# Prologue software-pipelined across steps (next step's mixing and features brought forward), with the low half of w1 moved to the vector engine and the step orders rewritten

A Trainium2 kernel in raw Bass, reviewed for correctness before it was run.

## The reference

~~~python
import numpy as np
import jax
import jax.numpy as jnp
def _softmax(x, axis=-1):
    return jax.nn.softmax(x, axis=axis)
def _gelu(x):
    return jax.nn.gelu(x, approximate=True)
def _silu(x):
    return jax.nn.silu(x)
def _sigmoid(x):
    return jax.nn.sigmoid(x)
def _layernorm(x, axis=-1, eps=1e-05):
    m = jnp.mean(x, axis=axis, keepdims=True)
    v = jnp.var(x, axis=axis, keepdims=True)
    return (x - m) / jnp.sqrt(v + eps)
def _scatter_add(tgt, idx, src, axis=0):
    return tgt.at[idx].add(src)
def _segment_sum(src, seg, n):
    return jax.ops.segment_sum(src, seg, n)
kernel_name = 'mk_vit_tower_d1_tok_img768_r4_7cfedf'
def setup_inputs(seed: int=0):
    np.random.seed(seed)
    _w = jnp.asarray
    def _rec_inputs():
        import jax
        import jax.numpy as jnp
        _rk = jax.random.key(seed)
        x = -0.000147625 + 0.999875 * jax.random.normal(jax.random.fold_in(_rk, 1), (64, 12, 224, 224), jnp.float32)
        return x
    x = _rec_inputs()
    def _L0_tok_setup():
        import jax, jax.numpy as jnp
        import numpy as np
        IMG = 224
        PATCH = 16
        EMBED = 192
        C = 12
        B = 64
        key = jax.random.key(seed)
        k1, k2 = jax.random.split(key)
        x = jax.random.normal(k1, (B, C, IMG, IMG), dtype=jnp.float32)
        channel_weights = jax.random.normal(k2, (C, EMBED), dtype=jnp.float32)
        return {'x': x, 'channel_weights': channel_weights}
    _L0_tok_all = _L0_tok_setup()
    _L0_tok_in = {k: v for k, v in _L0_tok_all.items() if k in ('channel_weights',)}
    del _L0_tok_all
    def _L0_attn_setup():
        import jax, jax.numpy as jnp
        import numpy as np
        import math
        DIM = 192
        NUM_HEADS = 12
        HEAD_DIM = DIM // NUM_HEADS
        ORDER = 2
        SCALE = HEAD_DIM ** (-0.5)
        key = jax.random.key(seed)
        ks = jax.random.split(key, 5)
        B, N, C = (8, 256, DIM)
        x = jax.random.normal(ks[0], (B, N, C), dtype=jnp.float32)
        w_qkv = jax.random.normal(ks[1], (C, 3 * C), dtype=jnp.float32) * C ** (-0.5)
        w_proj = jax.random.normal(ks[2], (C, C), dtype=jnp.float32) * C ** (-0.5)
        b_proj = jax.random.normal(ks[3], (C,), dtype=jnp.float32) * 0.02
        return {'x': x, 'w_qkv': w_qkv, 'w_proj': w_proj, 'b_proj': b_proj}
    _L0_attn_all = _L0_attn_setup()
    _L0_attn_in = {k: v for k, v in _L0_attn_all.items() if k in ('w_qkv', 'w_proj', 'b_proj')}
    del _L0_attn_all
    def _L0_ffn_setup():
        import jax, jax.numpy as jnp
        import numpy as np
        E, C, F, K = (8, 192, 768, 2)
        key = jax.random.key(seed)
        k0, k1, k2, k3 = jax.random.split(key, 4)
        B, T = (8, 512)
        return {'x': jax.random.normal(k0, (B, T, C), jnp.float32), 'router_w': jax.random.normal(k1, (E, C), jnp.float32) * 0.02, 'w1': jax.random.normal(k2, (E, C, F), jnp.float32) * 0.02, 'b1': jnp.zeros((E, F), jnp.float32), 'w2': jax.random.normal(k3, (E, F, C), jnp.float32) * 0.02, 'b2': jnp.zeros((E, C), jnp.float32)}
    _L0_ffn_all = _L0_ffn_setup()
    _L0_ffn_in = {k: v for k, v in _L0_ffn_all.items() if k in ('router_w', 'w1', 'b1', 'w2', 'b2')}
    del _L0_ffn_all
    return {'x': x, 'L0_tok_channel_weights': _L0_tok_in['channel_weights'], 'L0_attn_w_qkv': _L0_attn_in['w_qkv'], 'L0_attn_w_proj': _L0_attn_in['w_proj'], 'L0_attn_b_proj': _L0_attn_in['b_proj'], 'L0_ffn_router_w': _L0_ffn_in['router_w'], 'L0_ffn_w1': _L0_ffn_in['w1'], 'L0_ffn_b1': _L0_ffn_in['b1'], 'L0_ffn_w2': _L0_ffn_in['w2'], 'L0_ffn_b2': _L0_ffn_in['b2']}
def reference(x, L0_tok_channel_weights, L0_attn_w_qkv, L0_attn_w_proj, L0_attn_b_proj, L0_ffn_router_w, L0_ffn_w1, L0_ffn_b1, L0_ffn_w2, L0_ffn_b2):
    import jax
    import jax.numpy as jnp
    def _L0_tok_ref(x, channel_weights):
        import jax, jax.numpy as jnp
        import numpy as np
        IMG = 224
        PATCH = 16
        EMBED = 192
        C = 12
        B = 64
        Bb, Cc, H, W = x.shape
        K = PATCH
        n = H // K
        pooled = x.reshape(Bb, Cc, n, K, n, K).sum(axis=(3, 5))
        out = jnp.einsum('bcij,ce->bije', pooled, channel_weights)
        return out.reshape(Bb, n * n, EMBED)
    def _L0_attn_ref(x, w_qkv, w_proj, b_proj):
        import jax, jax.numpy as jnp
        import numpy as np
        import math
        DIM = 192
        NUM_HEADS = 12
        HEAD_DIM = DIM // NUM_HEADS
        ORDER = 2
        SCALE = HEAD_DIM ** (-0.5)
        B, N, C = x.shape
        H, Dh = (NUM_HEADS, HEAD_DIM)
        qkv = (x @ w_qkv).reshape(B, N, 3, H, Dh)
        qkv = jnp.transpose(qkv, (2, 0, 3, 1, 4))
        q, k, v = (qkv[0], qkv[1], qkv[2])
        q = q * SCALE
        qk = jnp.einsum('bhnd,bhmd->bhnm', q, k)
        attn = jnp.ones_like(qk)
        x_power = qk
        for i in range(1, ORDER + 1):
            attn = attn + x_power / math.factorial(i)
            if i < ORDER:
                x_power = x_power * qk
        attn = jax.nn.relu(attn)
        attn = attn / jnp.sum(attn, axis=-1, keepdims=True)
        out = jnp.einsum('bhnm,bhmd->bhnd', attn, v)
        out = jnp.transpose(out, (0, 2, 1, 3)).reshape(B, N, C)
        return out @ w_proj + b_proj
    def _L0_ffn_ref(x, router_w, w1, b1, w2, b2):
        import jax, jax.numpy as jnp
        import numpy as np
        E, C, F, K = (8, 192, 768, 2)
        B, T, Cc = x.shape
        flat = x.reshape(-1, Cc)
        logits = flat @ router_w.T
        probs = jax.nn.softmax(logits.astype(jnp.float32), axis=-1)
        top_w, top_i = jax.lax.top_k(probs, K)
        top_w = (top_w / top_w.sum(-1, keepdims=True)).astype(x.dtype)
        out = jnp.zeros_like(flat)
        for e in range(E):
            w_e = jnp.sum(top_w * (top_i == e), axis=-1)[:, None]
            h = jax.nn.gelu(flat @ w1[e] + b1[e], approximate=False)
            out = out + w_e * (h @ w2[e] + b2[e])
        return out.reshape(B, T, Cc)
    h = _L0_tok_ref(x, L0_tok_channel_weights)
    h = h + _L0_attn_ref(_layernorm(h, axis=-1), L0_attn_w_qkv, L0_attn_w_proj, L0_attn_b_proj)
    h = h + _L0_ffn_ref(_layernorm(h, axis=-1), L0_ffn_router_w, L0_ffn_w1, L0_ffn_b1, L0_ffn_w2, L0_ffn_b2)
    return h
_drawn_inputs = setup_inputs
def setup_inputs(seed=0):
    import zlib
    import numpy as np
    out = dict(_drawn_inputs(seed))
    spreads = {'L0_ffn_b1': (0.0, 0.8), 'L0_ffn_b2': (0.0, 2.0)}
    factors = {'L0_attn_w_qkv': 8.0,
     'L0_attn_w_proj': 8.0,
     'L0_attn_b_proj': 172.344,
     'L0_ffn_router_w': 8.0,
     'L0_ffn_w1': 8.0,
     'L0_ffn_w2': 8.0}
    for name, (base, spread) in spreads.items():
        noise = np.random.default_rng([zlib.crc32(name.encode()), seed]).standard_normal(out[name].shape)
        drawn = base * np.exp(spread * noise) if base else spread * noise
        out[name] = jnp.asarray(drawn.astype(out[name].dtype))
    for name, factor in factors.items():
        out[name] = (out[name] * factor).astype(out[name].dtype)
    return out
~~~

## The kernel before

This version passed the check below.

Parts that the change does not touch are left out, as marked.

~~~python
from contextlib import ExitStack
import numpy as np
import concourse.bass as bass
from concourse import mybir
ALU = mybir.AluOpType
ACT = mybir.ActivationFunctionType
F32 = mybir.dt.float32
F32R = mybir.dt.float32r
BF16 = mybir.dt.bfloat16
I32 = mybir.dt.int32
U32 = mybir.dt.uint32
AX = mybir.AxisListType
B, C, IMG, PATCH = 64, 12, 224, 16
G = IMG // PATCH
NTOK = G * G
E = 192
HEADS, HD = 12, 16
NE, FF = 8, 768
EPS = 1e-5
IPS = 4
STEPS = B // IPS
TOK = NTOK // 2
NT = 2 * IPS
EIGHTH = PATCH * PATCH // 8
GROUPS = IPS * C // 16
NSUM = GROUPS * NTOK
U = C + 1
NF = U * (U + 1) // 2
FOFF = [sum(U - a for a in range(i)) for i in range(U)]
HV = HD + 1
NV = HEADS * HV
ATT = E + U
KA = (ATT + 1) // 2
KB = ATT - KA
RES = E + NE
ROW = E + NE + 1
T = 512
TP = T // 128
MC = FF // 128
KH = E // 2
KB1 = E - 128
HF = FF // 2
FB = 5
TOKENS = B * NTOK
CAP = TOKENS + T
IDLE = NE * CAP
CHUNKS = 14
XSLOTS = 7
HALVES = 2
SUMS = NSUM // (CHUNKS * HALVES)
TILES_PER_STEP = 3
PRO = 4
WIDE = 4
MIDDLE = (STEPS - PRO + WIDE) * TILES_PER_STEP
SURE = (STEPS - PRO + 2) * TILES_PER_STEP
TU = TP // 2
TAIL = 3
TILES = MIDDLE + TAIL * TILES_PER_STEP
# ... lines 59 to 68 left out
_C = {}
_W = 0
# ... lines 71 to 76 left out
CONSTS = _W
def constants():
# ... lines 79 to 85 left out
    put("spread", np.tile(np.eye(C), (1, IPS)), C)
# ... lines 87 to 102 left out
    wv[0, :, HD] = 1
    put("wvinit", wv, U)
    put("iota", np.tile(np.arange(NE), (128, 1)), 128)
    put("base", np.tile(np.arange(NE) * CAP, (128, 1)), 128)
    t = np.arange(NT)
    put("ids", (t % IPS) * NTOK + (t // IPS) * TOK + np.arange(TOK)[:, None], TOK)
    put("tri", np.arange(TOK)[:, None] < np.where(np.arange(128) < TOK, np.arange(128), 0), TOK)
    pad = np.arange(TOKENS, TOKENS + T, dtype=np.int32).reshape(128, TP)
    return c, pad
STEP_ALONE = """S1 S2 P P S3 P P P P P P P P P P P S4 S5 P P P P S6.0 S6.1 S6.2 S6.3 S7.0 P P S7.1 S8.0 S8.1 S8.2 P S8.3 P
    S10 R V.0 V.1 V.2 P V.3 P P S11 P S9 Q0 Q1 P P Q2 P Q3""".split()
ORDER = [
    """S1 P P L J M2 S2 P N0 N1 N2 X0 M3 W0 N3 P P X1 P S3 S4 P I M4 M5 W1 P P Y N4 S5 N5""".split(),
    """M0 M1 M2 X0 S6.0 P S6.1 N0 N1 S6.2 P M3 X1 N2 P N3 W0 P S6.3 S7.0 <A S7.1 P P S8.0 L M4 M5 J S8.1 P P W1 P P""".split(),
    """M0 S8.2 S8.3 S10 R <A P <N4 <N5 <Y M1 M2 <I W0 V.0 S11 N0 P X0 M3 V.1 S9 N1 V.2 N2 Q0 P V.3 X1 W1 M4 Q1 Q2 P
       Q3 L P I P M5""".split(),
    """M0 <A <Y <N3 <N4 <N5 <J P P P M1""".split(),
]
LAST = """P S1 S2 S3 P P P P P P P P P S4 S5 P P P G0 S6.0 S6.1 S6.2 S6.3 S7.0 P S7.1 P G4 P P S8.0 S8.1 S8.2 S8.3 S10
    R V.0 V.1 V.2 P V.3 P P P S11 P G2 G1 S9 Q0 P Q1 Q2 Q3 P G3 P P P P""".split()
TAIL_ORDER = [
    """N0 M2 X0 W0 M3 X1 L J N1 M4 M5 W1""".split(),
    """M0 M1 <N2 <Y M2 <N3 <N4 <N5 <I N0 N1 X0 M3 L X1 N2 J M4 I W0 W1 M5 <A N3 N4 N5""".split(),
    """M0 <Y <A M1 M2 X0 W0 N0 M3 X1 N1 M4 M5 N2 L J A N3 N4 I W1 N5 Y""".split(),
    """M0 M1""".split(),
]
PARTS = CHUNKS * HALVES
assert STEP_ALONE.count("P") == sum(o.count("P") for o in ORDER) == LAST.count("P") == PARTS
def vit_layer(nc, x, cw, w_qkv, w_proj, b_proj, router, w1, b1, w2, b2, consts, padids, out):
    rows_d = nc.dram_tensor("rows_d", [IDLE + T, ROW], F32, kind="Internal").ap()
    b2_d = nc.dram_tensor("b2_d", [NE, 3, E], BF16, kind="Internal").ap()
    with ExitStack() as ctx:
        def sb(name, shape, dt=F32):
            return ctx.enter_context(nc.sbuf_tensor(name, shape, dt))
        def sem(name):
            return ctx.enter_context(nc.semaphore(name))
        ps = ctx.enter_context(nc.psum_tensor("ps", [128, 8, 512], F32))
        cst = sb("cst", [128, CONSTS])
        tri = sb("tri", [TOK, 128], BF16)
        ones = sb("ones", [128, 128], BF16)
        mix = cst[0:IPS * C, _C["mixinit"][0]:_C["mixinit"][0] + 2 * IPS * C]
        small = sb("small", [C, 4])
# ... lines 145 to 244 left out
        SETUP = {
# ... lines 246 to 277 left out
        s_xt, s_xa, s_xd = sem("rows_turned"), sem("xT_by_act"), sem("xT_by_dve")
        s_w1h, s_w1l = sem("w1_high_ready"), sem("w1_low_ready")
        s_h, s_hT = sem("hidden_ready"), sem("hidden_gelu")
        s_n, s_y, s_ys = sem("chunk_added"), sem("y_ready"), sem("y_scaled")
        s_gate = sem("gate_ready")
        s_avail = sem("lists_counted")
        s_waits = sem("waits_passed")
        s_ends = sem("list_ends_ready")
        NUMB, TURN, RESB = (1, 2, 0, 1), (2, 0, 1, 2), (0, 1, 2, 0)
        USES = ("M0", "M1", "M2", "X0", "M3", "X1", "M4", "M5")
        def bank(b, name):
            return 3 + (len(USES) * b + USES.index(name)) % 3
        in_tail = [False]
        at_end = [False]
        def groups(j):
            if isinstance(j, int):
                return TP if j < MIDDLE else TU
            return TU if in_tail[0] else TP
        def ybank(g, b, n):
            return 6 + n // 2 if g == TP else (0, 6, 7)[b % 3]
        def yout(g, b, n):
            return ps[:, ybank(g, b, n), (n % 2) * E:(n % 2 + 1) * E]
        def adds_before(j):
            if groups(j) == TP:
                return j * (16 * TP) + 16 * TP
            return (j - MIDDLE) * (16 * TU) + 16 * TP * (MIDDLE + 1)
        def factors(h):
            return ps[0:NF, 3 + h % FB, 0:4 * NF].rearrange("p (a b f) -> p b a f", a=2, b=2)
        now = [0, -1]
        def loads_to(ahead, each):
            return (now[0] + (now[1] + ahead) // TILES_PER_STEP) * each + each
        wv3 = const("wvinit", U).rearrange("p (h v) -> p h v", h=HEADS)
        outv = out[0:TOKENS].rearrange("(b h p) e -> b p h e", h=2, p=TOK)
        def tiles_do(eng, handlers, s=None, i=None, with_tiles=True, with_step=True, pooling=True, last=False):
            part = 0
            lists = [LAST if last else STEP_ALONE]
            if with_tiles:
                lists = TAIL_ORDER if at_end[0] else ORDER
            for b, names in enumerate(lists):
                for name in names:
                    before = name[0] == "<"
                    if name[before] in "LJKMWXNYAI":
                        if with_tiles and name[before] in handlers:
                            now[:] = [i, b - before]
                            handlers[name[before]](i * TILES_PER_STEP + b - before, (b - before) % 3,
                                                   *([int(name[before + 1:])] if name[before + 1:] else []))
                    elif name[0] == "P":
                        if with_step and pooling and "P" in handlers:
                            handlers["P"](s, part)
                        part += 1
                    elif with_step:
                        stage, quarter = (name.split(".") + [""])[0:2] if name[0] != "Q" else ("Q", name[1:])
                        if stage in handlers:
                            handlers[stage](s, *([int(quarter)] if quarter else []))
        def schedule(eng, handlers, before_tail=None):
            tiles_do(eng, handlers, s=0, with_tiles=False)
            with eng.Fori(1, PRO - 1) as s:
                tiles_do(eng, handlers, s=s, with_tiles=False)
            tiles_do(eng, handlers, s=PRO - 1, with_tiles=False, last=True)
            with eng.Fori(PRO, STEPS - 1) as s:
# ... lines 338 to 349 left out
        def after_first(s):
            return not isinstance(s, int) or s > 0
        def later(stage):
            return lambda s, *a: stage(s, *a) if after_first(s) else None
        def wait_first(eng, signal, value):
# ... lines 355 to 358 left out
        def _(sp):
# ... lines 360 to 378 left out
            for k in range(CHUNKS):
                sp.wait_ge(s_pooled, HALVES * (k + 1))
                load_chunk((k + XSLOTS) // CHUNKS, (k + XSLOTS) % CHUNKS)
            set_wait(sp, "pool", "pad")
            sp.dma_start(rows_d[IDLE:IDLE + T].rearrange("(p n) c -> p n c", n=TP), pad[:]).then_inc(d_pad, 16)
            sp.dma_start(out[TOKENS:TOKENS + T].rearrange("(p n) c -> p n c", n=TP),
# ... lines 385 to 389 left out
            def P(s, p):
                k = p // HALVES + XSLOTS
                if p % HALVES == HALVES - 1 and (k < CHUNKS or steps_left[0]):
                    sp.wait_ge(s_pooled, s * PARTS + PARTS + p + 1)
                    load_chunk(s + 1 + k // CHUNKS, k % CHUNKS)
            def load_rows(j, buf, listed, first=False):
                wait_first(sp, s_pick, j + 1)
                row = sp.value_load(seli[0:1, buf, 1:2], min_val=0, max_val=IDLE)
# ... lines 398 to 403 left out
                sp.dma_start(xr[:, buf, 0:g], rows_d[bass.ds(row, 128 * g)]
                             .rearrange("(p n) c -> p n c", n=g)).then_inc(d_rows[buf], 16)
            def load_w1(j, buf, first=False):
                e = sp.value_load(seli[0:1, buf, 0:1], min_val=0, max_val=NE - 1)
                if not first:
                    wait_first(sp, s_w1l, 2 * j - 3)
                    wait_first(sp, s_hT, j * MC - 2 * MC + 2)
                for q, landed in enumerate((d_w1[buf], d_late[buf])):
# ... lines 412 to 422 left out
            def J(j, b):
                load_w1(j + 2, (b + 2) % 3)
            def S10(s):
                if isinstance(s, int) and s < PRO - 1:
                    for e in range(s * NE // (PRO - 1), (s + 1) * NE // (PRO - 1)):
                        sp.dma_start(w2a[:, e].rearrange("p m f -> p (m f)"), w2[e]).then_inc(d_w2, 16)
                sp.wait_ge(s_h1, s * IPS + IPS)
                for hf in range(2):
                    sp.dma_start(outv[bass.ds(s * IPS, IPS), :, hf].rearrange("b p e -> p b e"),
                                 h1s[:, hf * IPS:(hf + 1) * IPS, 0:E]).then_inc(d_h1, 16)
            def G4(s):
                for j in range(2):
                    load_rows(j, j, PRO - 1, first=True)
# ... lines 436 to 467 left out
        def _(pool):
# ... lines 469 to 476 left out
            given("pool", "fills", nc.gpsimd.memset(rstd1[:], 1.0))
            pool.wait_ge(d_w, 16 * 7)
            set_wait(pool, "pool", "zeros")
            given("pool", "pad", nc.gpsimd.tensor_copy(pad[:, :, ROW - 1:ROW].bitcast(I32), padi[:].unsqueeze(2)))
            def Q(s, q):
                if q == 0:
                    wait_first(pool, s_norm, s * 4 + 4)
                    wait_first(pool, s_slots, s + 1)
                for t in (2 * q, 2 * q + 1):
                    for k in range(2):
                        pool.indirect_dma_start(
                            rows_d, bass.IndirectOffsetOnAxis(ap=sloti[:, k * NT + t:k * NT + t + 1], axis=0),
                            rows[:, t, :], None).then_inc(d_scat, 16)
            def A(j, b):
                g = groups(j)
                pool.wait_ge(d_add, adds_before(j))
                pool.sem_inc(s_free, 1)
                pool.wait_ge(s_idx, j + 1)
                wait_first(pool, s_ys, j * TP + 2 * TP)
                for n in range(g):
                    pool.indirect_dma_start(
                        out, bass.IndirectOffsetOnAxis(ap=ridx[:, b, n:n + 1], axis=0),
                        ys[:, b, n, :], None, compute_op=ALU.add).then_inc(d_add, 16)
            def W(j, b, q):
                if at_end[0]:
                    return
                nb = (b + 1) % 3
                cols = slice(q * FF // 2, (q + 1) * FF // 2)
                pool.wait_ge(s_w1h, j * 2 + 3 + q)
                nc.gpsimd.tensor_tensor(w1l[:, :, cols], w1r[:, nb, q], w1h[:, :, cols].bitcast(F32),
                                        ALU.subtract).then_inc(s_w1l, 1)
            def G0(s):
                wait_first(pool, d_pad, 32)
                for n in range(TP):
                    pool.indirect_dma_start(
                        out, bass.IndirectOffsetOnAxis(ap=padi[:, n:n + 1], axis=0),
                        pad[:, n, 0:E], None, compute_op=ALU.add).then_inc(d_add, 16)
            def G1(s):
                W(-1, -1, 0)
                W(-1, -1, 1)
            schedule(pool, {"Q": Q, "A": A, "W": W, "G0": G0, "G1": G1})
        @block.scalar
        def _(act):
            copy = nc.scalar.copy
            act.sem_inc(s_ys, TP)
            act.sem_inc(s_hT, 2)
            set_wait(act, "pe", "turned_res")
            turned = ps[0:KH, 1, 0:4 * KA].rearrange("p (a k) -> p a k", a=4)
            copy(resT[:, 0:2, :], turned[:, 0:2, :])
            given("act", "resT", copy(resT[:, 2:4, 0:KB], turned[:, 2:4, 0:KB]))
# ... lines 527 to 532 left out
            given("act", "qk", copy(qk[:].rearrange("p a h u -> p (a h u)"), ps[0:HD, 5, 0:2 * HEADS * U]))
            def S3(s):
                act.wait_ge(s_g, s + 1)
                copy(gts[:].rearrange("p i f -> p (i f)"), ps[0:U, 0, 0:IPS * NF]).then_inc(s_gts, 1)
                act.wait_ge(s_phT, s + 1)
                copy(phiT[:].rearrange("p (a b) -> p a b", a=2), ps[0:NF, 1:3, 0:IPS * TOK]).then_inc(s_phTs, 1)
            def S4(s):
                act.wait_ge(s_gw, s + 1)
                copy(gws[:].rearrange("p (a b) v -> p a (b v)", a=2), ps[0:NF, 0:2, 0:2 * NV]).then_inc(s_gws, 1)
            def S5(s):
                act.wait_ge(s_u, s + 1)
                hh = HEADS // 2
                w = hh * IPS * HV
                copy(us[:, 0:hh].rearrange("p h i v -> p (h i v)"), ps[0:NF, 2, 0:w])
                copy(us[:, hh:HEADS].rearrange("p h i v -> p (h i v)"), ps[0:NF, 0, 0:w]).then_inc(s_us, 1)
            def S7(s, g):
                act.wait_ge(s_turn, s * 4 + 2 * g + 1)
                copy(attA[:, g * IPS * TOK:(g + 1) * IPS * TOK],
                     ps[0:KA, TURN[2 * g], 0:IPS * TOK]).then_inc(s_tA, 1)
            def S8(s, q):
                if q == 0:
                    if after_first(s):
                        act.wait_ge(d_h1, s * 32)
                act.wait_ge(s_res, s * 4 + q + 1)
                copy(h1s[:, 2 * q:2 * q + 2, :],
                     ps[0:TOK, RESB[q], 0:2 * RES].rearrange("p (a r) -> p a r", a=2)).then_inc(s_h1, 1)
            def V(s, q):
                if q == 0:
# ... lines 561 to 568 left out
            def M(j, b, m):
# ... lines 570 to 574 left out
                nc.scalar.activation(hid[:, m % 3, 0:128 * g], ps[:, bank(b, f"M{m}"), 0:128 * g], ACT.Gelu,
                                     bias=b1s[:, b, m:m + 1]).then_inc(s_hT, 1)
            def W(j, b, q, first=False):
                nb = (b + 1) % 3
                cols = slice(q * FF // 2, (q + 1) * FF // 2)
# ... lines 580 to 586 left out
            def X(j, b, q):
# ... lines 588 to 590 left out
                if q == 0:
                    copy(xh[:, nb, 0:128 * g], ps[:, bank(b, "X0"), 0:128 * g]).then_inc(s_xa, 1)
                else:
                    copy(xb[KB1:128, nb, 0:128 * g], ps[KB1:128, bank(b, "X1"), 0:128 * g]).then_inc(s_xa, 1)
            def Y(j, b):
                act.wait_ge(s_gate, j + 1)
                act.wait_ge(s_free, j + 1)
                g = groups(j)
                for i in range(g):
# ... lines 600 to 603 left out
                    nc.scalar.activation(ys[:, b, i, :], yout(g, b, i), ACT.Copy,
                                         scale=gate[:, b, i:i + 1]).then_inc(s_ys, TP // g)
            def G1(s):
                now[:] = [0, -1]
                W(-1, -1, 0, first=True)
                W(-1, -1, 1, first=True)
            def G2(s):
                now[:] = [0, -1]
                X(-1, -1, 0)
# ... lines 613 to 631 left out
        def _(pe):
# ... lines 633 to 643 left out
            given("pe", "turned", last)
            set_wait(pe, "pool", "fills")
            set_wait(pe, "dve", "cwT")
            for hf in range(2):
# ... lines 648 to 686 left out
            given("pe", "amat", last)
            def S1(s):
                pe.wait_ge(s_pooled, s * PARTS + PARTS)
                for hf in range(2):
# ... lines 691 to 694 left out
                last.then_inc(s_mix, 1)
            def S3(s):
                pe.wait_ge(s_phi, s + 1)
                for i in range(IPS):
# ... lines 699 to 705 left out
                last.then_inc(s_phT, 1)
            def S4(s):
                pe.wait_ge(s_gts, s + 1)
                pe.wait_ge(s_phTs, s + 1)
# ... lines 710 to 712 left out
                last.then_inc(s_gw, 1)
            def S5(s):
                pe.wait_ge(s_gws, s + 1)
                for h in range(HEADS):
# ... lines 717 to 720 left out
                last.then_inc(s_u, 1)
            def S6(s, q):
                if q == 0:
                    pe.wait_ge(s_us, s + 1)
                elif q == 3:
                    pe.wait_ge(s_att, s * 4 + 1)
                for t in (2 * q, 2 * q + 1):
                    last = mm(ps[0:TOK, NUMB[q], (t % 2) * NV:(t % 2 + 1) * NV],
                              phiT[:, t * TOK:(t + 1) * TOK], us[:, :, t % IPS, :], start=True, stop=True)
                    if t % 2:
                        last.then_inc(s_num, 1)
            def S7(s, g):
                for c in range(2):
                    k, w, o = 2 * g + c, (KA, KB)[c], (0, KA)[c]
# ... lines 735 to 739 left out
                    last.then_inc(s_turn, 1)
            def S8(s, q):
                pe.wait_ge(s_tA, s * 2 + (1, 2, 2, 2)[q])
                pe.wait_ge(s_tB, s * 2 + (1, 1, 2, 2)[q])
                if q == 3:
                    pe.wait_ge(s_h1, s * 4 + 1)
                for t in (2 * q, 2 * q + 1):
                    o = ps[0:TOK, RESB[q], (t % 2) * RES:(t % 2 + 1) * RES]
                    mm(o, attA[:, t * TOK:(t + 1) * TOK], resA[:], start=True, stop=False)
                    last = mm(o, attB[:, t * TOK:(t + 1) * TOK], resB[:], start=False, stop=True)
                last.then_inc(s_res, 1)
            def S9(s):
                pe.wait_ge(s_mask, s + 1)
                w = (NT + 1) * NE
                mm(ps[:, 2, 0:w], tri[:], mask[:], start=True, stop=False)
                for k in range(1, NT + 1):
                    last = mm(ps[:, 2, k * NE:w], ones[0:TOK], mask[:, 0:w - k * NE], start=False, stop=k == NT)
                last.then_inc(s_rank, 1)
            def M(j, b, m):
                if m % 3 == 0:
                    pe.wait_ge(s_w1l, j * 2 + 1 + m // 3)
                if m == 0:
                    pe.wait_ge(s_xd, j * 2 + 2)
                elif m == 4:
                    pe.wait_ge(s_xd, j * 2 + 3)
                else:
                    pe.wait_ge(s_hT, j * MC + {1: 1, 2: 2, 3: 4, 5: 6}[m])
                g = groups(j)
# ... lines 768 to 773 left out
                last.then_inc(s_h, 1)
            def X(j, b, q, first=False):
                nb = (b + 1) % 3
                if q == 0:
# ... lines 778 to 784 left out
            def N(j, b, m):
# ... lines 786 to 792 left out
                for n in range(g):
                    cols = slice(n * 128, (n + 1) * 128)
                    if m == 0 and n % 2 == 0:
                        pe.wait_ge(s_ys, j * TP + (n + 2 if g == TP else 0))
                        mm(ps[:, ybank(g, b, n), 0:2 * E].rearrange("p (a e) -> p a e", a=2), ones[:],
                           b2t[:, b, :].unsqueeze(1).to_broadcast([128, 2, E]), start=True, stop=False)
# ... lines 799 to 802 left out
                last.then_inc(s_n, 1)
            def G2(s):
                now[:] = [0, -1]
                X(-1, -1, 0, first=True)
# ... lines 807 to 818 left out
            set_wait(pe, "dve", "mixg")
            S1(0)
            selg = const("selg", U)
            for h in range(HEADS):
                if h >= FB:
                    set_wait(pe, "dve", f"score{h - FB}")
                for k in range(4):
                    last = mm(ps[0:NF, 3 + h % FB, k * NF:(k + 1) * NF], selg[:, k * NF:(k + 1) * NF],
                              bmat[:, h, (k % 2) * NF:(k % 2 + 1) * NF], start=True, stop=True)
                given("pe", f"factors{h}", last)
                if h == 4:
                    S3(0)
                elif h == 9:
                    S4(0)
            set_wait(pe, "dve", "score")
            schedule(pe, {"S1": later(S1), "S3": later(S3), "S4": later(S4), "S5": S5, "S6": S6, "S7": S7, "S8": S8,
                          "S9": S9, "M": M, "X": X, "N": N, "G2": G2, "G3": G3})
        @block.vector
        def _(dve):
            V = nc.vector
            links = {"step": 44, "pick": 9, "gate": 1}
            own_sem = {"step": s_dve, "pick": s_dvp, "gate": s_dvg}
            pos_ = {k: 0 for k in links}
            def mark(ins, kind="step"):
                pos_[kind] += 1
                return ins.then_inc(own_sem[kind], 1)
            def own(i, kind="step", alone=False):
                wait = wait_first if alone else type(dve).wait_ge
                wait(dve, own_sem[kind], i * links[kind] + pos_[kind])
            def bc(ap, n):
                return ap.unsqueeze(len(ap.shape)).to_broadcast(list(ap.shape) + [n])
            def P(s, p, first=False):
                k, h = p // HALVES, p % HALVES
                if p == 0 and not first:
# ... lines 853 to 855 left out
                V.tensor_reduce(red[:, p * SUMS:(p + 1) * SUMS], xbuf[:, k % XSLOTS, h], AX.X,
                                ALU.add).then_inc(s_pooled, 1)
            n_set = [0]
            n_early = [0]
# ... lines 860 to 903 left out
            given("dve", "b2", V.tensor_copy(b2s[:, 2], b2f[:, 0]))
            def inverse_root(s, y, v):
                mark(V.tensor_scalar(y.bitcast(I32), v.bitcast(I32), -0.5, float(0x5f3759df), ALU.mult, ALU.add))
                own(s)
                for _ in range(3):
                    mark(V.tensor_tensor(newton[:, 0], y, y, ALU.mult))
                    own(s)
                    mark(V.scalar_tensor_tensor(out=newton[:, 1], in0=newton[:, 0], scalar=-0.5, in1=v,
                                                op0=ALU.mult, op1=ALU.mult))
                    own(s)
                    mark(V.scalar_tensor_tensor(out=y, in0=newton[:, 1], scalar=1.5, in1=y,
                                                op0=ALU.add, op1=ALU.mult))
                    own(s)
            att_ch = att[:, :, E:E + C]
            def S2(s):
                dve.wait_ge(s_mix, s + 1)
                mixed = ps[0:TOK, 1, 0:192].rearrange("p (a b c) -> p a b c", a=2, b=2 * IPS)
                att4 = att_ch.rearrange("p (a b) c -> p a b c", a=2)
                mark(V.tensor_copy(att4, mixed[:, :, 0:IPS]))
                own(s)
                mark(V.tensor_tensor(prod[:].rearrange("p (a b) c -> p a b c", a=2), att4, mixed[:, :, IPS:2 * IPS],
                                     ALU.mult))
                own(s)
                mark(V.tensor_reduce(var1[:], prod[:], AX.X, ALU.add))
                own(s)
                mark(V.tensor_scalar(var1[:], var1[:], EPS, None, ALU.add))
                own(s)
                inverse_root(s, rstd1[:], var1[:])
                mark(V.tensor_tensor(phi[:, :, 1:U], att_ch, bc(rstd1[:], C), ALU.mult))
                own(s)
                for i in range(1, U):
                    last = V.tensor_tensor(phi[:, :, FOFF[i]:FOFF[i] + U - i], phi[:, :, i:U],
                                           phi[:, :, i:i + 1].to_broadcast([TOK, NT, U - i]), ALU.mult)
                last.then_inc(s_phi, 1)
            def S6(s, q):
                dve.wait_ge(s_num, s * 4 + q + 1)
                num = ps[0:TOK, NUMB[q], 0:2 * NV].rearrange("p (a h v) -> p a h v", a=2, h=HEADS)
                if q:
                    dve.wait_ge(s_att, s * 4 + q)
                mark(V.reciprocal(rden[:].unsqueeze(3), num[:, :, :, HD:HV]))
                own(s)
                V.tensor_tensor(att[:, 2 * q:2 * q + 2, 0:E].rearrange("p a (h d) -> p a h d", h=HEADS),
                                num[:, :, :, 0:HD], bc(rden[:], HD), ALU.mult).then_inc(s_att, 1)
            def S7(s, g):
                dve.wait_ge(s_turn, s * 4 + 2 * g + 2)
                V.tensor_copy(attB[:, g * IPS * TOK:(g + 1) * IPS * TOK],
                              ps[0:KB, TURN[2 * g + 1], 0:IPS * TOK]).then_inc(s_tB, 1)
            def S8(s, q):
                dve.wait_ge(s_h1, s * 4 + q + 1)
                for t in (2 * q, 2 * q + 1):
                    V.bn_stats(stats[:, t, :], h1s[:, t, 0:E])
                    last = V.max(top[:, t, :], h1s[:, t, E:RES])
                mark(last)
            def S10(s):
                own(s, alone=True)
                for t in range(NT):
# ... lines 960 to 970 left out
                V.tensor_tensor(mask[:, 0:NT * NE].rearrange("p (t e) -> p t e", t=NT), hot[:, 0:NT, :],
                                hot[:, NT:2 * NT, :], ALU.add).then_inc(s_mask, 1)
            def R(s):
                inverse_root(s, rstd2[:], var2[:])
                V.scalar_tensor_tensor(out=shift2[:].unsqueeze(2), in0=mv[:, :, 0:1], scalar=-1.0,
                                       in1=rstd2[:].unsqueeze(2), op0=ALU.mult, op1=ALU.mult)
                V.tensor_tensor(gap[:], gap[:], rstd2[:], ALU.mult).then_inc(s_gap, 1)
            def S11(s):
                if after_first(s):
                    dve.wait_ge(d_scat, s * (32 * NT))
                mark(V.tensor_copy(rows[:, :, ROW - 1:ROW].bitcast(I32), ids[:].unsqueeze(2)))
                own(s)
                mark(V.tensor_scalar(ids[:], ids[:], float(IPS * NTOK), None, ALU.add))
                dve.wait_ge(s_th, s + 1)
                V.tensor_scalar(gk[:, 0], th[:], 0.5, 0.5, ALU.mult, ALU.add)
                mark(V.tensor_scalar(gk[:, 1], th[:], -0.5, 0.5, ALU.mult, ALU.add))
                own(s)
                mark(V.tensor_tensor(hotw[:], hot[:], bc(gk[:].rearrange("p k t -> p (k t)"), NE), ALU.mult))
                own(s)
                mark(V.tensor_tensor(rows[:, :, E:E + NE], hotw[:, 0:NT, :], hotw[:, NT:2 * NT, :], ALU.add))
            def S9(s):
                dve.wait_ge(s_rank, s + 1)
                own(s)
                mark(V.tensor_tensor(pos[:].rearrange("p (t e) -> p t e", t=NT),
                                ps[0:TOK, 2, 0:NT * NE].rearrange("p (t e) -> p t e", t=NT),
                                base[0:TOK].unsqueeze(1).to_broadcast([TOK, NT, NE]), ALU.add))
                own(s)
                mark(V.tensor_tensor(base[:], ps[:, 2, NT * NE:(NT + 1) * NE], base[:], ALU.add))
                own(s)
                mark(V.tensor_tensor(hotw[:].rearrange("p (k t) e -> p k (t e)", k=2),
                                     hot[:].rearrange("p (k t) e -> p k (t e)", k=2),
                                     pos[:].unsqueeze(1).to_broadcast([TOK, 2, NT * NE]), ALU.mult))
                own(s)
                V.tensor_reduce(sloti[:], hotw[:], AX.X, ALU.max).then_inc(s_slots, 1)
                assert pos_["step"] == links["step"], pos_
            def count_rows(n):
                V.tensor_copy(avail[:], base[:]).then_inc(s_avail, 1)
                wait_first(dve, s_avail, n)
            primed = []
            def S1(s):
                pos_["step"] = 0
                if primed:
                    count_rows(s - PRO + 2)
            def L(j, b):
                nb = (b + 2) % 3
                pos_["pick"] = 0
                def then(ins, alone=False):
                    mark(ins, "pick")
                    own(j + 2, "pick", alone)
                then(V.tensor_tensor(pend[:], avail[:], cons[:], ALU.subtract), alone=True)
                then(V.max(pmax[:], pend[:]), alone=True)
# ... lines 1022 to 1034 left out
                assert pos_["pick"] == links["pick"], pos_
            def X(j, b, q, first=False):
                nb = (b + 1) % 3
                g = groups(j + 1)
                if q == 0:
                    dve.wait_ge(s_xa, j * 2 + 3)
                    V.tensor_tensor(xl[:, nb, 0:128 * g], ps[:, bank(b, "X0"), 0:128 * g],
                                    xh[:, nb, 0:128 * g].bitcast(F32), ALU.subtract).then_inc(s_xd, 1)
                    dve.wait_ge(d_rows[nb], loads_to(1, 16))
                    if not first:
                        dve.wait_ge(s_gate, j + 1)
                    mark(V.tensor_tensor(gmul[:, 0:g], xr[:, nb, 0:g, E:E + NE],
                                         hotE[:, nb].unsqueeze(1).to_broadcast([128, g, NE]), ALU.mult), "gate")
                    pos_["gate"] = 1
                    own(j + 1, "gate")
                    V.tensor_reduce(gate[:, nb, 0:g], gmul[:, 0:g], AX.X, ALU.add).then_inc(s_gate, 1)
                else:
                    dve.wait_ge(s_xa, j * 2 + 4)
                    V.tensor_tensor(xb[0:KB1, nb, 0:128 * g], ps[KB1:128, bank(b, "X1"), 0:128 * g],
                                    xb[KB1:128, nb, 0:128 * g].bitcast(F32), ALU.subtract).then_inc(s_xd, 1)
            def W(j, b, q):
                if not at_end[0]:
                    return
                nb = (b + 1) % 3
                cols = slice(q * FF // 2, (q + 1) * FF // 2)
                if isinstance(j, int) and j == MIDDLE - WIDE * TILES_PER_STEP and q == 0:
                    dve.wait_ge(s_w1l, j * 2 + 2)
                dve.wait_ge(s_w1h, j * 2 + 3 + q)
                V.tensor_tensor(w1l[:, :, cols], w1r[:, nb, q], w1h[:, :, cols].bitcast(F32),
                                ALU.subtract).then_inc(s_w1l, 1)
            def I(j, b):
                nb = (b + 1) % 3
                dve.wait_ge(s_free, j + 2)
                g = groups(j + 1)
                V.tensor_reduce(ridx[:, nb, 0:g], xr[:, nb, 0:g, ROW - 1:ROW].bitcast(I32), AX.X,
                                ALU.max).then_inc(s_idx, 1)
            def G0(s):
                count_rows(1)
                L(-2, -2)
                L(-1, -1)
            def G2(s):
                now[:] = [0, -1]
                primed.append(True)
# ... lines 1078 to 1080 left out
            def list_ends():
                V.tensor_copy(endi[:], base[0:1, :]).then_inc(s_ends, 1)
                count_rows(STEPS - PRO + 2)
            pool_first(4)
            set_wait(dve, "pe", "amat")
            given("dve", "amat", V.scalar_tensor_tensor(
                out=amat[:], in0=ps[0:U, 6, 0:HEADS * U].rearrange("p (h u) -> p h u", h=HEADS), scalar=HD ** -0.5,
                in1=const("e00", U).unsqueeze(1).to_broadcast([U, HEADS, U]), op0=ALU.mult, op1=ALU.add))
            set_wait(dve, "pool", "fills")
            pool_first(PARTS - 12)
            S2(0)
            for h in range(HEADS):
                if h in (2, 4, 6, 8, 10):
                    for _ in range(3 if h == 2 else 1):
                        P(0, n_early[0])
                        n_early[0] += 1
                set_wait(dve, "act", f"factors{h}")
                if h:
                    set_wait(dve, "dve", f"score{h - 1}")
                link(V.tensor_tensor(atmp[:], factors(h)[:, 0], afac[:, h % 2], ALU.mult))
                given("dve", f"score{h}", V.tensor_tensor(score[:, h, :], atmp[:, 0], atmp[:, 1], ALU.add))
            set_wait(dve, "dve", f"score{HEADS - 1}")
            given("dve", "score", V.tensor_scalar(score[0:1, :, 0:1], score[0:1, :, 0:1], 0.5, None, ALU.add))
            def P_left(s, p):
                if after_first(s) or p >= n_early[0]:
                    P(s, p)
            schedule(dve, {"P": P_left, "S1": later(S1), "S2": later(S2), "S6": S6, "S7": S7, "S8": S8, "S10": S10, "R": R,
                           "S11": S11, "S9": S9, "L": L, "X": X, "I": I, "W": W, "G0": G0, "G2": G2},
                     before_tail=list_ends)
    return nc
_INS = ["x", "L0_tok_channel_weights", "L0_attn_w_qkv", "L0_attn_w_proj", "L0_attn_b_proj", "L0_ffn_router_w",
        "L0_ffn_w1", "L0_ffn_b1", "L0_ffn_w2", "L0_ffn_b2"]
def kernel(**inputs):
    import concourse.bacc as bacc
    from concourse.bass_utils import run_bass_kernel_spmd as run
    nc = bacc.Bacc("TRN2", target_bir_lowering=False, num_devices=1)
    arrays, args = {}, []
    def give(name, a):
        arrays[name] = np.ascontiguousarray(a)
        args.append(nc.dram_tensor(name, arrays[name].shape, mybir.dt.from_np(arrays[name].dtype),
# ... lines 1121 to 1136 left out
    args.append(nc.dram_tensor("result", (TOKENS + T, E), F32, kind="ExternalOutput").ap())
# ... lines 1138 to 1141 left out
~~~

## The change

While steps run alone, the next step's mixing matmul and its layernorm/feature chain (S1 and S2) are brought forward into the current step as T1 and T2, so the next step can start directly with S3. The rank result of these steps goes to PSUM bank 6, because S3 of the next step may now run before DVE has read the ranks. The low half of w1 for each following tile is now computed by DVE (Z) instead of Pool, which leaves Pool free for the scatters and output adds. The order lists are rewritten around these moves.

~~~diff
--- before.py
+++ after.py
@@ -108,26 +108,27 @@
     put("ids", (t % IPS) * NTOK + (t // IPS) * TOK + np.arange(TOK)[:, None], TOK)
     put("tri", np.arange(TOK)[:, None] < np.where(np.arange(128) < TOK, np.arange(128), 0), TOK)
     pad = np.arange(TOKENS, TOKENS + T, dtype=np.int32).reshape(128, TP)
     return c, pad
-STEP_ALONE = """S1 S2 P P S3 P P P P P P P P P P P S4 S5 P P P P S6.0 S6.1 S6.2 S6.3 S7.0 P P S7.1 S8.0 S8.1 S8.2 P S8.3 P
-    S10 R V.0 V.1 V.2 P V.3 P P S11 P S9 Q0 Q1 P P Q2 P Q3""".split()
+STEP_ALONE = """S3 P P P P P P P P P P P P P P P P S4 S5 P P S6.0 S6.1 P S6.2 P S6.3 S7.0 P P S7.1 P P S8.0 P S8.1 P S8.2 P P S8.3
+    T1 S10 T2 R V.0 V.1 S11 V.2 V.3 S9 Q0 Q1 Q2 Q3""".split()
 ORDER = [
-    """S1 P P L J M2 S2 P N0 N1 N2 X0 M3 W0 N3 P P X1 P S3 S4 P I M4 M5 W1 P P Y N4 S5 N5""".split(),
-    """M0 M1 M2 X0 S6.0 P S6.1 N0 N1 S6.2 P M3 X1 N2 P N3 W0 P S6.3 S7.0 <A S7.1 P P S8.0 L M4 M5 J S8.1 P P W1 P P""".split(),
-    """M0 S8.2 S8.3 S10 R <A P <N4 <N5 <Y M1 M2 <I W0 V.0 S11 N0 P X0 M3 V.1 S9 N1 V.2 N2 Q0 P V.3 X1 W1 M4 Q1 Q2 P
-       Q3 L P I P M5""".split(),
-    """M0 <A <Y <N3 <N4 <N5 <J P P P M1""".split(),
+    """S1 M2 S2 P P L J P N0 N1 N2 X0 M3 W0 X1 S3 N3 P Z0 P P S4 P I M4 M5 W1 P P Z1 P P P Y N4 S5 N5""".split(),
+    """M0 M1 M2 X0 S6.0 P S6.1 N0 N1 S6.2 P M3 X1 N2 P N3 W0 P S6.3 S7.0 <A S7.1 Z0 P P S8.0 L M4 M5 J S8.1 P P W1 P Z1 P""".split(),
+    """M0 S8.2 S8.3 S10 R <A P <N4 <N5 <Y M1 M2 <I W0 V.0 S11 N0 P X0 Z0 M3 V.1 N1 V.2 N2 P X1 S9 V.3 W1 M4 Q0 Q1 Q2
+       I P L Q3 Z1 P P M5""".split(),
+    """M0 <A <Y <N3 <N4 <N5 <J M1""".split(),
 ]
-LAST = """P S1 S2 S3 P P P P P P P P P S4 S5 P P P G0 S6.0 S6.1 S6.2 S6.3 S7.0 P S7.1 P G4 P P S8.0 S8.1 S8.2 S8.3 S10
+LAST = """S3 P P P P P P P P P P S4 S5 P P P G0 S6.0 S6.1 S6.2 S6.3 S7.0 P S7.1 P G4 P P S8.0 S8.1 S8.2 S8.3 S10
     R V.0 V.1 V.2 P V.3 P P P S11 P G2 G1 S9 Q0 P Q1 Q2 Q3 P G3 P P P P""".split()
 TAIL_ORDER = [
-    """N0 M2 X0 W0 M3 X1 L J N1 M4 M5 W1""".split(),
-    """M0 M1 <N2 <Y M2 <N3 <N4 <N5 <I N0 N1 X0 M3 L X1 N2 J M4 I W0 W1 M5 <A N3 N4 N5""".split(),
-    """M0 <Y <A M1 M2 X0 W0 N0 M3 X1 N1 M4 M5 N2 L J A N3 N4 I W1 N5 Y""".split(),
+    """N0 M2 X0 W0 Z0 M3 X1 L J N1 M4 M5 W1 Z1""".split(),
+    """M0 M1 <N2 <Y M2 <N3 <N4 <N5 <I N0 N1 X0 M3 L X1 N2 J M4 I W0 Z0 W1 Z1 M5 <A N3 N4 N5""".split(),
+    """M0 <Y <A M1 M2 X0 W0 Z0 N0 M3 X1 N1 M4 M5 N2 L J A N3 N4 I W1 Z1 N5 Y""".split(),
     """M0 M1""".split(),
 ]
 PARTS = CHUNKS * HALVES
+LOW_BY_DVE = (0, 1, 2)
 assert STEP_ALONE.count("P") == sum(o.count("P") for o in ORDER) == LAST.count("P") == PARTS
 def vit_layer(nc, x, cw, w_qkv, w_proj, b_proj, router, w1, b1, w2, b2, consts, padids, out):
     rows_d = nc.dram_tensor("rows_d", [IDLE + T, ROW], F32, kind="Internal").ap()
     b2_d = nc.dram_tensor("b2_d", [NE, 3, E], BF16, kind="Internal").ap()
@@ -288,8 +289,9 @@
         def bank(b, name):
             return 3 + (len(USES) * b + USES.index(name)) % 3
         in_tail = [False]
         at_end = [False]
+        rank_bank = [2]
         def groups(j):
             if isinstance(j, int):
                 return TP if j < MIDDLE else TU
             return TU if in_tail[0] else TP
@@ -309,15 +311,16 @@
         wv3 = const("wvinit", U).rearrange("p (h v) -> p h v", h=HEADS)
         outv = out[0:TOKENS].rearrange("(b h p) e -> b p h e", h=2, p=TOK)
         def tiles_do(eng, handlers, s=None, i=None, with_tiles=True, with_step=True, pooling=True, last=False):
             part = 0
+            rank_bank[0] = 2 if with_tiles or last else 6
             lists = [LAST if last else STEP_ALONE]
             if with_tiles:
                 lists = TAIL_ORDER if at_end[0] else ORDER
             for b, names in enumerate(lists):
                 for name in names:
                     before = name[0] == "<"
-                    if name[before] in "LJKMWXNYAI":
+                    if name[before] in "LJKMWZXNYAI":
                         if with_tiles and name[before] in handlers:
                             now[:] = [i, b - before]
                             handlers[name[before]](i * TILES_PER_STEP + b - before, (b - before) % 3,
                                                    *([int(name[before + 1:])] if name[before + 1:] else []))
@@ -496,13 +499,15 @@
                 for n in range(g):
                     pool.indirect_dma_start(
                         out, bass.IndirectOffsetOnAxis(ap=ridx[:, b, n:n + 1], axis=0),
                         ys[:, b, n, :], None, compute_op=ALU.add).then_inc(d_add, 16)
-            def W(j, b, q):
-                if at_end[0]:
+            def Z(j, b, q):
+                if at_end[0] or b in LOW_BY_DVE:
                     return
                 nb = (b + 1) % 3
                 cols = slice(q * FF // 2, (q + 1) * FF // 2)
+                if q == 0 and b - 1 in LOW_BY_DVE:
+                    pool.wait_ge(s_w1l, j * 2 + 2)
                 pool.wait_ge(s_w1h, j * 2 + 3 + q)
                 nc.gpsimd.tensor_tensor(w1l[:, :, cols], w1r[:, nb, q], w1h[:, :, cols].bitcast(F32),
                                         ALU.subtract).then_inc(s_w1l, 1)
             def G0(s):
@@ -511,11 +516,11 @@
                     pool.indirect_dma_start(
                         out, bass.IndirectOffsetOnAxis(ap=padi[:, n:n + 1], axis=0),
                         pad[:, n, 0:E], None, compute_op=ALU.add).then_inc(d_add, 16)
             def G1(s):
-                W(-1, -1, 0)
-                W(-1, -1, 1)
-            schedule(pool, {"Q": Q, "A": A, "W": W, "G0": G0, "G1": G1})
+                Z(-1, -1, 0)
+                Z(-1, -1, 1)
+            schedule(pool, {"Q": Q, "A": A, "Z": Z, "G0": G0, "G1": G1})
         @block.scalar
         def _(act):
             copy = nc.scalar.copy
             act.sem_inc(s_ys, TP)
@@ -750,11 +755,11 @@
                 last.then_inc(s_res, 1)
             def S9(s):
                 pe.wait_ge(s_mask, s + 1)
                 w = (NT + 1) * NE
-                mm(ps[:, 2, 0:w], tri[:], mask[:], start=True, stop=False)
+                mm(ps[:, rank_bank[0], 0:w], tri[:], mask[:], start=True, stop=False)
                 for k in range(1, NT + 1):
-                    last = mm(ps[:, 2, k * NE:w], ones[0:TOK], mask[:, 0:w - k * NE], start=False, stop=k == NT)
+                    last = mm(ps[:, rank_bank[0], k * NE:w], ones[0:TOK], mask[:, 0:w - k * NE], start=False, stop=k == NT)
                 last.then_inc(s_rank, 1)
             def M(j, b, m):
                 if m % 3 == 0:
                     pe.wait_ge(s_w1l, j * 2 + 1 + m // 3)
@@ -830,9 +835,12 @@
                     S3(0)
                 elif h == 9:
                     S4(0)
             set_wait(pe, "dve", "score")
-            schedule(pe, {"S1": later(S1), "S3": later(S3), "S4": later(S4), "S5": S5, "S6": S6, "S7": S7, "S8": S8,
+            def T1(s):
+                pe.wait_ge(s_h1, s * 4 + 2)
+                S1(s + 1)
+            schedule(pe, {"S1": S1, "T1": T1, "S3": later(S3), "S4": later(S4), "S5": S5, "S6": S6, "S7": S7, "S8": S8,
                           "S9": S9, "M": M, "X": X, "N": N, "G2": G2, "G3": G3})
         @block.vector
         def _(dve):
             V = nc.vector
@@ -914,28 +922,35 @@
                     mark(V.scalar_tensor_tensor(out=y, in0=newton[:, 1], scalar=1.5, in1=y,
                                                 op0=ALU.add, op1=ALU.mult))
                     own(s)
             att_ch = att[:, :, E:E + C]
-            def S2(s):
+            def S2(s, round=None):
+                if round is None:
+                    round = s
                 dve.wait_ge(s_mix, s + 1)
                 mixed = ps[0:TOK, 1, 0:192].rearrange("p (a b c) -> p a b c", a=2, b=2 * IPS)
                 att4 = att_ch.rearrange("p (a b) c -> p a b c", a=2)
                 mark(V.tensor_copy(att4, mixed[:, :, 0:IPS]))
-                own(s)
+                own(round)
                 mark(V.tensor_tensor(prod[:].rearrange("p (a b) c -> p a b c", a=2), att4, mixed[:, :, IPS:2 * IPS],
                                      ALU.mult))
-                own(s)
+                own(round)
                 mark(V.tensor_reduce(var1[:], prod[:], AX.X, ALU.add))
-                own(s)
+                own(round)
                 mark(V.tensor_scalar(var1[:], var1[:], EPS, None, ALU.add))
-                own(s)
-                inverse_root(s, rstd1[:], var1[:])
+                own(round)
+                inverse_root(round, rstd1[:], var1[:])
                 mark(V.tensor_tensor(phi[:, :, 1:U], att_ch, bc(rstd1[:], C), ALU.mult))
-                own(s)
+                own(round)
                 for i in range(1, U):
                     last = V.tensor_tensor(phi[:, :, FOFF[i]:FOFF[i] + U - i], phi[:, :, i:U],
                                            phi[:, :, i:i + 1].to_broadcast([TOK, NT, U - i]), ALU.mult)
                 last.then_inc(s_phi, 1)
+            ahead = []
+            def T2(s):
+                before = pos_["step"]
+                S2(s + 1, s)
+                ahead.append(pos_["step"] - before)
             def S6(s, q):
                 dve.wait_ge(s_num, s * 4 + q + 1)
                 num = ps[0:TOK, NUMB[q], 0:2 * NV].rearrange("p (a h v) -> p a h v", a=2, h=HEADS)
                 if q:
@@ -991,19 +1006,23 @@
             def S9(s):
                 dve.wait_ge(s_rank, s + 1)
                 own(s)
                 mark(V.tensor_tensor(pos[:].rearrange("p (t e) -> p t e", t=NT),
-                                ps[0:TOK, 2, 0:NT * NE].rearrange("p (t e) -> p t e", t=NT),
+                                ps[0:TOK, rank_bank[0], 0:NT * NE].rearrange("p (t e) -> p t e", t=NT),
                                 base[0:TOK].unsqueeze(1).to_broadcast([TOK, NT, NE]), ALU.add))
                 own(s)
-                mark(V.tensor_tensor(base[:], ps[:, 2, NT * NE:(NT + 1) * NE], base[:], ALU.add))
+                mark(V.tensor_tensor(base[:], ps[:, rank_bank[0], NT * NE:(NT + 1) * NE], base[:], ALU.add))
                 own(s)
                 mark(V.tensor_tensor(hotw[:].rearrange("p (k t) e -> p k (t e)", k=2),
                                      hot[:].rearrange("p (k t) e -> p k (t e)", k=2),
                                      pos[:].unsqueeze(1).to_broadcast([TOK, 2, NT * NE]), ALU.mult))
                 own(s)
                 V.tensor_reduce(sloti[:], hotw[:], AX.X, ALU.max).then_inc(s_slots, 1)
-                assert pos_["step"] == links["step"], pos_
+                if ahead:
+                    assert pos_["step"] == links["step"] + ahead.pop(), pos_
+                    pos_["step"] -= links["step"]
+                else:
+                    assert pos_["step"] == links["step"], pos_
             def count_rows(n):
                 V.tensor_copy(avail[:], base[:]).then_inc(s_avail, 1)
                 wait_first(dve, s_avail, n)
             primed = []
@@ -1051,14 +1070,14 @@
                 else:
                     dve.wait_ge(s_xa, j * 2 + 4)
                     V.tensor_tensor(xb[0:KB1, nb, 0:128 * g], ps[KB1:128, bank(b, "X1"), 0:128 * g],
                                     xb[KB1:128, nb, 0:128 * g].bitcast(F32), ALU.subtract).then_inc(s_xd, 1)
-            def W(j, b, q):
-                if not at_end[0]:
+            def Z(j, b, q):
+                if not at_end[0] and b not in LOW_BY_DVE:
                     return
                 nb = (b + 1) % 3
                 cols = slice(q * FF // 2, (q + 1) * FF // 2)
-                if isinstance(j, int) and j == MIDDLE - WIDE * TILES_PER_STEP and q == 0:
+                if q == 0:
                     dve.wait_ge(s_w1l, j * 2 + 2)
                 dve.wait_ge(s_w1h, j * 2 + 3 + q)
                 V.tensor_tensor(w1l[:, :, cols], w1r[:, nb, q], w1h[:, :, cols].bitcast(F32),
                                 ALU.subtract).then_inc(s_w1l, 1)
@@ -1103,10 +1122,10 @@
             given("dve", "score", V.tensor_scalar(score[0:1, :, 0:1], score[0:1, :, 0:1], 0.5, None, ALU.add))
             def P_left(s, p):
                 if after_first(s) or p >= n_early[0]:
                     P(s, p)
-            schedule(dve, {"P": P_left, "S1": later(S1), "S2": later(S2), "S6": S6, "S7": S7, "S8": S8, "S10": S10, "R": R,
-                           "S11": S11, "S9": S9, "L": L, "X": X, "I": I, "W": W, "G0": G0, "G2": G2},
+            schedule(dve, {"P": P_left, "S1": S1, "S2": S2, "T2": T2, "S6": S6, "S7": S7, "S8": S8, "S10": S10, "R": R,
+                           "S11": S11, "S9": S9, "L": L, "X": X, "I": I, "Z": Z, "G0": G0, "G2": G2},
                      before_tail=list_ends)
     return nc
 _INS = ["x", "L0_tok_channel_weights", "L0_attn_w_qkv", "L0_attn_w_proj", "L0_attn_b_proj", "L0_ffn_router_w",
         "L0_ffn_w1", "L0_ffn_b1", "L0_ffn_w2", "L0_ffn_b2"]
~~~

## The check

The check is the build for the chip, then a run in the instruction-level simulator with its race detector on. The run must end, and the outputs must be finite and agree with the reference within bounds. The ways it can end:

A. it passes
B. a data race: two accesses to the same memory (SBUF, PSUM or DRAM) that nothing orders, a PSUM bank conflict among them
C. a semaphore race: a wait that different increments can meet, or an increment or clear that is not ordered with a wait and can change what the wait sees
D. deadlock or hang: instructions wait on each other for ever, whether the build finds the cycle, the simulator stops, or the run times out
E. NaN or inf turns up in an output or on the way
F. wrong values: finite, but they differ from the reference by more than the check allows
G. a read of memory that was never written or still holds another tile's data, or an access out of bounds
H. the build refuses the kernel: no space, an operand or instruction that the hardware rules do not allow, or a check of the builder such as low-precision accumulation
I. the chip stops the program with an error

## The review, before the run

**DVE's own counter (`s_dve`, 44 links).** S2 makes 15 marks: 4, then 10 in `inverse_root`, then 1. After setup `pos_` is 15.
- A lone step then adds S6 4, S8 4, S10 3, T2 15, R 10, S11 5 and S9 3, reaching 59 = 44 + 15.
- That matches `links["step"] + ahead.pop()`. Subtracting 44 leaves 15 for the next round, and the traced Fori body also starts and ends at 15.
- LAST has no T2: 15 + 29 = 44. ORDER resets `pos_` in S1.
- `own(round)` inside T2 waits for s·44 + 27…41, which are marks really made in that round.

**Bank 1 under T1.** S8.1 is the last earlier user, and ACT reads it. `pe.wait_ge(s_h1, s * 4 + 2)` is exactly that copy. T1 also waits for s_pooled ≥ (s+2)·28, and all 28 P parts precede S8.3 on DVE. PE has T1 before S9 and DVE has S10 before T2, so s_mix and s_mask form no cycle.

**S3(s+1) running before DVE's S9(s).** s_phi now arrives before DVE reads the ranks, so bank 2 would be overwritten. `rank_bank` gives 6 in lone steps.
- Bank 6 was last used by setup factors, and PE passes `set_wait(pe, "dve", "score")` first.
- S9(s+1) waits for s_mask, which follows DVE's waited reads of S9(s). N0 of the first tile comes much later.
- LAST and ORDER keep bank 2, where S2(s+1) still follows S9(s).
- Banks 0 and 2 of S8 have been copied before s_phi, because DVE's S8.3 waits for s_h1 ≥ 4s+4 before T2.

**SBUF under T2.** `att_ch` was last read by S7's transposes, and DVE waited for s_turn. `phi` was last read by S3(s), which precedes s_num. `newton` is shared with R, but each `inverse_root` ends in `own`. `red` is next written by P(s+1,0), after T2 has already waited for s_mix.

**s_w1l.** Pool's G1 calls Z(-1,-1,q). Since b = -1 is outside LOW_BY_DVE, it makes increments 1 and 2. DVE's Z(j,0) waits for `j * 2 + 2`, then makes 2j+3 and 2j+4, so the handover at j = 0 is ordered. PE's M0 needs 2j+1 and M3 needs 2j+2, both unchanged.

Overwriting w1l is safe through s_w1h, provided ACT's W still waits for the M matmuls. The tail already used this arrangement on DVE.

**Deadlock in ORDER.**
- Z0(2) precedes I(2) on DVE, so PE's M0 in list 3 can pass.
- Z1(2) needs W1(2), then PE's M5(2), which needs only the gelu of M3.
- - At worst I(2) needs Pool past Q0–Q3, and S9 precedes it on DVE.
- N3 now follows X1 and S3 on PE. It needs the gelu of M3, which ACT does before its S3, and list 1 already ran X1 before N2.
- SP's J values 6i+1, 6i+3 and 6i+5 are met by Z(3i-1,0), Z(3i,0) and Z(3i+1,0), all earlier.
- Pool's A and Q have explicit waits and did not need the removed W.

**Counts and operands.** P: 28 in STEP_ALONE, 12+10+6+0 in ORDER, 28 in LAST. S1(3) and S2(3) come from T1(2) and T2(2); S1(4) comes from ORDER. Z keeps W's operands and dtypes, and DVE already ran them in the tail. No buffer grows, and numerics do not change.

**Least trust.** The handover of w1l work to DVE, together with the omitted end of `schedule` and ACT's omitted W waits. If the last tiles filter handlers by the letter W, Z could wait for an s_w1h that never comes. The visible `tiles_do` has no such filter. A missed ordering in the earlier S3(s+1) would be the next candidate.

Chances: A 80%, B 8%, C 2%, D 6%, E 0.5%, F 1.5%, G 1%, H 1%, I 0%.

Forecast: A.

## The result

The version passed the check. It also gave the right result on a Trainium2 chip.

## Why

One run of the check and one chip run passed. No earlier try is shown, and every slip below is not run.

**Position of T1 and T2 against the P parts.** In `STEP_ALONE` all 28 `P` now stand before `S8.3`, and `T1 S10 T2 … S9` follow.
- PE's T1 calls `S1(s + 1)`, which waits for s_pooled of 28(s+2), that is, for every P of step s on DVE.
- DVE reaches T2 and waits for s_mix of s+2, which T1 gives.
- PE then reaches S9, whose s_mask comes from DVE's S10, and S10 stands before T2. So the waits form no cycle.
- Had one P stayed after T2, DVE in T2 would wait for PE's T1, while T1 waits for a P that stands behind T2 on DVE. The old list had such P parts, between `V.2` and `Q3`.

**Bank 1.** S1 of the next step writes where S8.1 left its result. `pe.wait_ge(s_h1, s * 4 + 2)` waits for ACT's copy of it. The present list orders this a second way: two P stand after S8.2 on DVE, S8.2 waits for s_h1 of 4s+3, and T1 needs those two P. The explicit wait stays necessary for a list with no P after S8.1.

**Bank of the ranks.** S3 of step s+1 writes banks 1 and 2 once s_phi is s+2. T2 now gives that value before DVE's S9(s) has read the ranks, so bank 2 would no longer be protected. `rank_bank[0] = 2 if with_tiles or last else 6` moves the ranks.
- In bank 6, the setup's factors have been read before `set_wait(pe, "dve", "score")` passes.
- The next S9 waits for s_mask, which DVE raises only after S9(s).
- LAST and ORDER can keep bank 2, because S2 of the following step comes after S9 on DVE.
- PE and DVE each set the value in their own walk through `tiles_do`, so they agree.

**DVE's counter s_dve.** S2 makes 15 marks. A lone round makes the 29 others of its own step and the 15 of T2, and ends at 59 = 44 + 15. S9 asserts this and takes 44 off. `S2(s + 1, s)` keeps the own-waits at 44s + 27 to 44s + 41. With s+1 as the round, DVE would wait for 44 marks more than it had made, and those stand behind the wait on the same engine: a hang. LAST has no T2 and ends at 44, and S1 resets the count in ORDER.

**Scratch of T2.** `att_ch` is read by S7's turns, and DVE's S7 has waited for s_turn of 4s+4. `phi` was read by S3(s), before s_num. `newton` is shared with R, and `inverse_root` ends in an own-wait.

**s_w1l.** Pool's G1 makes increments 1 and 2, since b = -1 is not in `LOW_BY_DVE`. DVE's Z(j, q) makes 2j+3+q, and M(j+1) waits for 2j+3 and 2j+4. Two engines raise this semaphore, so order is needed where they change over. `if q == 0: dve.wait_ge(s_w1l, j * 2 + 2)` gives it at j = 0, where the old wait stood only at the start of the tail.

**Not settled.** The lines of ACT's W that wait before w1h is overwritten, the end of `schedule`, the marks of S10 (3 by subtraction from 44) and the start value of s_free are left out. That they fit rests on the passing run. Whether the new order is faster is not shown.

## On a chip

A simulator pass leaves open the chip's own timing, above all in the long T2 chain: the Trainium skill's page "VectorE: DVE Perf Modes" reports that back-to-back Vector instructions can read stale data when no semaphore lies between a write and its read. The code puts an own-wait after each dependent step of that chain, and the chip run gave the right result; its speed, and runs on other inputs, are not shown.

## The review in hindsight

The forecast A was right. The deciding steps were three: 59 = 44 + 15 for the own-waits, "all 28 P parts precede S8.3 on DVE" for the absence of a cycle, and the finding that s_phi now arrives before the ranks are read, which makes the move out of bank 2, or a new wait, necessary. The handover of s_w1l was followed to the exact increments.

One step is stated more firmly than it could be read: "S10 3" is a remainder from 44, since that body is left out. The claim that "I(2) needs Pool past Q0–Q3" likewise leans on a start value of s_free that is left out. The review named ACT's W waits and the end of `schedule` as the least certain, which is fair, as those lines are left out too. It did not see that bank 1 is also ordered through the last two P parts; that changes nothing in the verdict.

## What to carry to other kernels

When a stage of the next step is brought forward, list every buffer and PSUM bank whose protection came only from the old order, and give each a new wait or a new place, as the ranks got here; check the new place's earlier and later users in the same way. Check that everything the early stage waits for stands before its consumer on the engine that produces it. Recount per-round semaphore totals with the borrowed marks, and where two engines raise one semaphore and different increments could meet a wait on it, order the increments at the handover, as the wait does here.
